# Attention prologue of each batch: later B/C convolution and C·B product, with segment units on swapped PSUM banks

A Trainium2 kernel in raw Bass, reviewed for correctness before it was run.

## The reference

~~~python
import numpy as np
import jax
import jax.numpy as jnp
def _softmax(x, axis=-1):
    return jax.nn.softmax(x, axis=axis)
def _gelu(x):
    return jax.nn.gelu(x, approximate=True)
def _silu(x):
    return jax.nn.silu(x)
def _sigmoid(x):
    return jax.nn.sigmoid(x)
def _layernorm(x, axis=-1, eps=1e-05):
    m = jnp.mean(x, axis=axis, keepdims=True)
    v = jnp.var(x, axis=axis, keepdims=True)
    return (x - m) / jnp.sqrt(v + eps)
def _scatter_add(tgt, idx, src, axis=0):
    return tgt.at[idx].add(src)
def _segment_sum(src, seg, n):
    return jax.ops.segment_sum(src, seg, n)
kernel_name = 'mk_adaln_d1_jaxref_r8_3d2d8e'
def setup_inputs(seed: int=0):
    np.random.seed(seed)
    _w = jnp.asarray
    def _L0_attn_setup():
        import jax, jax.numpy as jnp
        import numpy as np
        B_, S_, E_ = (1, 256, 256)
        NH, P_, N_, G_, K_, CS = (64, 64, 128, 1, 4, 32)
        INTER = NH * P_
        CONV_DIM = INTER + 2 * G_ * N_
        PROJ = INTER + CONV_DIM + NH
        EPS = 1e-05
        def segsum(x):
            L = x.shape[-1]
            i = jnp.arange(L)
            strict = i[:, None] > i[None, :]
            X = jnp.where(strict, x[..., :, None], 0.0)
            S = jnp.cumsum(X, axis=-2)
            return jnp.where(i[:, None] >= i[None, :], S, -jnp.inf)
        key = jax.random.key(seed)
        ks = jax.random.split(key, 6)
        return {'input_states': jax.random.normal(ks[0], (B_, S_, E_), dtype=jnp.float32), 'mask': jnp.ones((B_, 1, S_), dtype=jnp.int32), 'W_in': jax.random.normal(ks[1], (PROJ, E_), dtype=jnp.float32) * 0.02, 'conv_w': jax.random.normal(ks[2], (CONV_DIM, K_), dtype=jnp.float32) * 0.2, 'conv_b': jnp.zeros((CONV_DIM,), dtype=jnp.float32), 'dt_bias': jnp.ones((NH,), dtype=jnp.float32), 'A_log': jnp.log(jnp.arange(1, NH + 1, dtype=jnp.float32)), 'D': jnp.ones((NH,), dtype=jnp.float32), 'norm_w': jnp.ones((INTER,), dtype=jnp.float32), 'W_out': jax.random.normal(ks[3], (E_, INTER), dtype=jnp.float32) * 0.02}
    _L0_attn_in = _L0_attn_setup()
    def _L0_ffn_setup():
        import jax, jax.numpy as jnp
        import numpy as np
        B, S, H = (2, 64, 256)
        E, I, K = (64, 176, 6)
        NS = 2
        SH_I = I * NS
        key = jax.random.key(seed)
        ks = jax.random.split(key, 6)
        s = 0.02
        return {'hidden_states': jax.random.normal(ks[0], (B, S, H), jnp.float32), 'gate_w': jax.random.normal(ks[1], (E, H), jnp.float32) * s, 'experts_w1': jax.random.normal(ks[2], (E, I, H), jnp.float32) * s, 'experts_w2': jax.random.normal(ks[3], (E, H, I), jnp.float32) * s, 'shared_gate_up': jax.random.normal(ks[4], (2 * SH_I, H), jnp.float32) * s, 'shared_down': jax.random.normal(ks[5], (H, SH_I), jnp.float32) * s}
    _L0_ffn_in = _L0_ffn_setup()
    _L0_c = _w((lambda *s: np.random.randn(*s).astype(np.float32) * 0.05)(4, 256))
    _L0_wmod = _w((lambda *s: np.random.randn(*s).astype(np.float32) * 0.05)(256, 6 * 256) * 256 ** (-0.5))
    _d = {'L0_attn_input_states': _L0_attn_in['input_states'], 'L0_attn_mask': _L0_attn_in['mask'], 'L0_attn_W_in': _L0_attn_in['W_in'], 'L0_attn_conv_w': _L0_attn_in['conv_w'], 'L0_attn_conv_b': _L0_attn_in['conv_b'], 'L0_attn_dt_bias': _L0_attn_in['dt_bias'], 'L0_attn_A_log': _L0_attn_in['A_log'], 'L0_attn_D': _L0_attn_in['D'], 'L0_attn_norm_w': _L0_attn_in['norm_w'], 'L0_attn_W_out': _L0_attn_in['W_out'], 'L0_ffn_gate_w': _L0_ffn_in['gate_w'], 'L0_ffn_experts_w1': _L0_ffn_in['experts_w1'], 'L0_ffn_experts_w2': _L0_ffn_in['experts_w2'], 'L0_ffn_shared_gate_up': _L0_ffn_in['shared_gate_up'], 'L0_ffn_shared_down': _L0_ffn_in['shared_down'], 'L0_c': _L0_c, 'L0_wmod': _L0_wmod}
    _x0 = _d['L0_attn_input_states']
    _d['L0_attn_input_states'] = jax.random.normal(jax.random.fold_in(jax.random.key(seed), 1), (4, 512, 256), dtype=_x0.dtype)
    del _x0
    return _d
def reference(L0_attn_input_states, L0_attn_mask, L0_attn_W_in, L0_attn_conv_w, L0_attn_conv_b, L0_attn_dt_bias, L0_attn_A_log, L0_attn_D, L0_attn_norm_w, L0_attn_W_out, L0_ffn_gate_w, L0_ffn_experts_w1, L0_ffn_experts_w2, L0_ffn_shared_gate_up, L0_ffn_shared_down, L0_c, L0_wmod):
    def _L0_attn_ref(input_states, mask, W_in, conv_w, conv_b, dt_bias, A_log, D, norm_w, W_out):
        import jax, jax.numpy as jnp
        import numpy as np
        B_, S_, E_ = (1, 256, 256)
        NH, P_, N_, G_, K_, CS = (64, 64, 128, 1, 4, 32)
        INTER = NH * P_
        CONV_DIM = INTER + 2 * G_ * N_
        PROJ = INTER + CONV_DIM + NH
        EPS = 1e-05
        def segsum(x):
            L = x.shape[-1]
            i = jnp.arange(L)
            strict = i[:, None] > i[None, :]
            X = jnp.where(strict, x[..., :, None], 0.0)
            S = jnp.cumsum(X, axis=-2)
            return jnp.where(i[:, None] >= i[None, :], S, -jnp.inf)
        B, S, E = input_states.shape
        proj = input_states @ W_in.T
        gate = proj[..., :INTER]
        h_BC = proj[..., INTER:INTER + CONV_DIM]
        dt = proj[..., INTER + CONV_DIM:]
        xpad = jnp.pad(h_BC, ((0, 0), (K_ - 1, 0), (0, 0)))
        conv = conv_b
        for i in range(K_):
            conv = conv + xpad[:, i:i + S, :] * conv_w[:, i]
        h_BC = jax.nn.silu(conv)
        hidden = h_BC[..., :INTER]
        Bm = h_BC[..., INTER:INTER + G_ * N_]
        Cm = h_BC[..., INTER + G_ * N_:]
        A = -jnp.exp(A_log)
        dt = jnp.clip(jax.nn.softplus(dt + dt_bias), 0.0)
        Hs = hidden.reshape(B, S, NH, P_).astype(jnp.float32)
        Bm = jnp.tile(Bm.reshape(B, S, G_, N_).astype(jnp.float32), (1, 1, NH // G_, 1))
        Cm = jnp.tile(Cm.reshape(B, S, G_, N_).astype(jnp.float32), (1, 1, NH // G_, 1))
        D_resid = D[None, None, :, None] * Hs
        Hdt = Hs * dt[..., None]
        At = A * dt
        C_ = S // CS
        Hc = Hdt.reshape(B, C_, CS, NH, P_)
        Ac = At.reshape(B, C_, CS, NH)
        Bc = Bm.reshape(B, C_, CS, NH, N_)
        Cc = Cm.reshape(B, C_, CS, NH, N_)
        Ap = jnp.transpose(Ac, (0, 3, 1, 2))
        A_cum = jnp.cumsum(Ap, axis=-1)
        L_tri = jnp.exp(segsum(Ap))
        Gm = jnp.einsum('bclhn,bcshn->bclsh', Cc, Bc)
        M = Gm * jnp.transpose(L_tri, (0, 2, 3, 4, 1))
        Yd = jnp.einsum('bclsh,bcshp->bclhp', M, Hc)
        decay = jnp.exp(A_cum[..., -1:] - A_cum)
        Bd = Bc * jnp.transpose(decay, (0, 2, 3, 1))[..., None]
        states = jnp.einsum('bclhn,bclhp->bchpn', Bd, Hc)
        Sd = jnp.transpose(jnp.exp(A_cum), (0, 2, 3, 1))
        Yoff = jnp.einsum('bclhn,bchpn->bclhp', Cc, states) * Sd[..., None]
        y = (Yd + Yoff).reshape(B, S, NH, P_) + D_resid
        y = y.reshape(B, S, INTER)
        yf = y.astype(jnp.float32) * jax.nn.silu(gate.astype(jnp.float32))
        var = jnp.mean(yf * yf, axis=-1, keepdims=True)
        yn = norm_w * (yf * jax.lax.rsqrt(var + EPS))
        return yn @ W_out.T
    def _L0_ffn_ref(hidden_states, gate_w, experts_w1, experts_w2, shared_gate_up, shared_down):
        import jax, jax.numpy as jnp
        import numpy as np
        B, S, H = (2, 64, 256)
        E, I, K = (64, 176, 6)
        NS = 2
        SH_I = I * NS
        orig_shape = hidden_states.shape
        x = hidden_states.reshape(-1, orig_shape[-1])
        router_logits = x @ gate_w.T
        probs = jax.nn.softmax(router_logits, axis=-1)
        topk_w, topk_idx = jax.lax.top_k(probs, K)
        topk_w = topk_w / jnp.sum(topk_w, axis=-1, keepdims=True)
        combine = jnp.sum(jax.nn.one_hot(topk_idx, E, dtype=x.dtype) * topk_w[..., None], axis=1)
        h = jax.nn.silu(jnp.einsum('th,eih->tei', x, experts_w1))
        y = jnp.einsum('tei,ehi->teh', h, experts_w2)
        routed_out = jnp.einsum('teh,te->th', y, combine)
        gu = x @ shared_gate_up.T
        g, u = jnp.split(gu, 2, axis=-1)
        shared_out = jax.nn.silu(g) * u @ shared_down.T
        return (routed_out + shared_out).reshape(orig_shape)
    x = L0_attn_input_states
    mod = (_silu(L0_c) @ L0_wmod).reshape(L0_c.shape[0], 6, 1, -1)
    sa, ca, ga, sb, cb, gb = (mod[:, 0], mod[:, 1], mod[:, 2], mod[:, 3], mod[:, 4], mod[:, 5])
    ga = (2 * (ga >= 0) - 1) * jnp.maximum(jnp.abs(ga), 0.25)
    gb = (2 * (gb >= 0) - 1) * jnp.maximum(jnp.abs(gb), 0.25)
    h = _layernorm(x, axis=-1) * (1 + ca) + sa
    x = x + ga * _L0_attn_ref(h, L0_attn_mask, L0_attn_W_in, L0_attn_conv_w, L0_attn_conv_b, L0_attn_dt_bias, L0_attn_A_log, L0_attn_D, L0_attn_norm_w, L0_attn_W_out)
    h = _layernorm(x, axis=-1) * (1 + cb) + sb
    x = x + gb * _L0_ffn_ref(h, L0_ffn_gate_w, L0_ffn_experts_w1, L0_ffn_experts_w2, L0_ffn_shared_gate_up, L0_ffn_shared_down)
    return x
_drawn_inputs = setup_inputs
def setup_inputs(seed=0):
    import zlib
    import numpy as np
    out = dict(_drawn_inputs(seed))
    spreads = {'L0_attn_conv_b': (0.0, 0.1),
     'L0_attn_dt_bias': (1.0, 0.6),
     'L0_attn_D': (1.0, 0.2),
     'L0_attn_norm_w': (1.0, 0.2)}
    factors = {'L0_attn_A_log': 8.0,
     'L0_ffn_gate_w': 8.0,
     'L0_ffn_experts_w1': 8.0,
     'L0_ffn_experts_w2': 8.0,
     'L0_ffn_shared_gate_up': 8.0,
     'L0_ffn_shared_down': 8.0}
    for name, (base, spread) in spreads.items():
        noise = np.random.default_rng([zlib.crc32(name.encode()), seed]).standard_normal(out[name].shape)
        drawn = base * np.exp(spread * noise) if base else spread * noise
        out[name] = jnp.asarray(drawn.astype(out[name].dtype))
    for name, factor in factors.items():
        out[name] = (out[name] * factor).astype(out[name].dtype)
    return out
~~~

## The kernel before

This version passed the check below.

Parts that the change does not touch are left out, as marked.

~~~python
from contextlib import ExitStack
import numpy as np
import concourse.bass as bass
from concourse import mybir
P = 128
F32 = mybir.dt.float32
F32R = mybir.dt.float32r
U32 = mybir.dt.uint32
ALU = mybir.AluOpType
ACT = mybir.ActivationFunctionType
AX_X = mybir.AxisListType.X
BATCH, SEQ, EMB = 4, 512, 256
HEADS, HEAD_DIM, STATE, TAPS, CHUNK = 64, 64, 128, 4, 32
INTER = HEADS * HEAD_DIM
EXPERTS, EXP_INNER, TOP_K = 64, 176, 6
SHARED_INNER = 2 * EXP_INNER
EPS = 1e-5
TOKENS = BATCH * SEQ
KE = EMB // P
TILES = SEQ // P
PAIRS = INTER // P
CPT = P // CHUNK
SEG = HEADS * CHUNK
SEG_UNIT = 2 * SEQ
UNITS_PER_TILE = SEG // SEG_UNIT
HPU = SEG_UNIT // CHUNK
IN_COLS = 2 * KE * P
NW_AT, D_AT, TAP_AT = 0, 1, 2
SCALARS = TAP_AT + TAPS + 1
W1_COLS = KE * EXP_INNER
IHALF = EXP_INNER // 2
ECOLS = W1_COLS + 2 * EMB
HALVES = 2
BPH = BATCH // HALVES
SH_CHUNKS = -(-SHARED_INNER // P)
UNITS = SH_CHUNKS * BPH
GTILES = TOKENS // P
ETILES = (TOKENS * TOP_K) // P + EXPERTS
EROWS = ETILES * P
DEEP = 4
ZERO_COLS = EROWS * EMB // (BATCH * PAIRS // 2 * P)
TINY = -1.0
# ... lines 43 to 49 left out
def routing_constants():
    k = np.arange(P)
    return np.concatenate([k[:, None] < k[None, :], (k[:, None] <= k[None, :])[:, :EXPERTS],
                           np.tile(np.arange(ETILES), (P, 1)), np.tile(np.arange(GTILES) * P, (P, 1))], 1).astype(np.float32)
def program(nc, x_t, in_w, out_w, scalars, bc_w, bc_conv, dt_w, dt_bias, a_log, c_t, mod_w, gate_w, shared_w,
            shared_d, expert_w, const, route_const, grouped, outputs, out_t):
    ctx = ExitStack()
    with ctx:
        def sem(name):
            return ctx.enter_context(nc.semaphore(name))
        START = {"wi_lo": 2, "wo_lo": 2, "gate": 2, "y_done": 2, "out_mm": 2, "y_sq": 2, "y_hi": 2, "attn_res": 1,
# ... lines 61 to 65 left out
        def sb(name, shape, dt=F32, on=ctx):
            return on.enter_context(nc.sbuf_tensor(name, shape, dt))
        CONSTS = 4 * P + 2 * CHUNK
# ... lines 69 to 97 left out
        RC = P + EXPERTS + ETILES + GTILES
# ... lines 99 to 204 left out
        bank = [ctx.enter_context(nc.psum_tensor(f"bank{i}", [P, SEQ], F32)) for i in range(8)]
# ... lines 206 to 212 left out
        S = {}
# ... lines 214 to 235 left out
        SETUP = 7 * 16
# ... lines 237 to 300 left out
        def _(pe):
# ... lines 302 to 306 left out
            def norm(phase):
# ... lines 308 to 316 left out
                for b in range(BATCH):
# ... lines 318 to 331 left out
                    for t in range(TILES):
                        i = mm(p_rstd[r % 2][:, t * P:(t + 1) * P], ones, rdiag[:, r % 2, t, :], start=True, stop=True)
                    i.then_inc(S["rstd_mm"], 1)
            def slot(b, j, par, do_in=True, do_mid=True, do_out="mid"):
                g = b * PAIRS + j
                x = bass.ds(b * SEQ, SEQ)
                if do_in:
                    pe.wait_ge(S["wi_lo"], START["wi_lo"] + g + 1)
                    pe.wait_ge(S["taps"], START["taps"] + (TAPS - 1) * g)
                    for k in range(KE):
                        w = slice((KE + k) * P, (KE + k + 1) * P)
                        i = split_mm(p_hid[:, :], wi_hi[:, par, w], wi_lo[:, par, w], h_hi[:, k, x], h_lo[:, k, x],
                                     k == 0, k == KE - 1)
                    i.then_inc(S["hid"], 1)
                if do_mid:
                    q = 1 - par
                    pe.wait_ge(S["silu_x"], g)
# ... lines 349 to 352 left out
                if do_in:
                    pe.wait_ge(S["silu_g"], START["silu_g"] + g)
                    for k in range(KE):
                        w = slice(k * P, (k + 1) * P)
                        i = split_mm(p_gate[:, :], wi_hi[:, par, w], wi_lo[:, par, w], h_hi[:, k, x], h_lo[:, k, x],
                                     k == 0, k == KE - 1)
                    i.then_inc(S["gate"], 1)
                if do_mid:
                    pe.wait_ge(S["xt_done"], START["xt_done"] + g)
                    pe.wait_ge(S["m_done"], g)
                    pe.wait_ge(S["y_skip"], START["y_skip"] + g - 1)
                    for t in range(TILES):
                        for hd in range(2):
                            i = mm(p_y[:, t * P:(t + 1) * P], xt[:, t, hd * HEAD_DIM:hd * HEAD_DIM + P], m[:, t, hd, :],
                                   start=hd == 0, stop=hd == 1)
                    i.then_inc(S["ssm"], 1)
                if do_out:
                    pe.wait_ge(S["y_lo"], g - 1)
                    pe.wait_ge(S["wo_lo"], START["wo_lo"] + g - 1)
                    for k in range(KE):
                        w = slice(k * P, (k + 1) * P)
                        i = split_mm(p_out[k][:, :], wo_hi[:, par, w], wo_lo[:, par, w], y_hi[:, par, :], y_lo[:, par, :],
                                     do_out == "first", do_out == "last")
                    i.then_inc(S["out_mm"], 1)
            pe.wait_ge(S["mod_in"], 3 * 16)
            pe.wait_ge(S["silu_c"], 1)
            for n in range(6 * KE):
                for k in range(KE):
                    i = mm(p_out[0][:, n * BATCH:(n + 1) * BATCH], modw[:, k, n * P:(n + 1) * P], cact[:, k, :],
                           start=k == 0, stop=k == KE - 1)
            i.then_inc(S["mod_mm"], 1)
            pe.wait_ge(S["x_in"], 16 * BATCH)
            norm(0)
            pe.wait_ge(S["setup_lo"], 3)
            pe.wait_ge(S["normed_lo"], BATCH * KE)
            with pe.Fori(0, BATCH) as b:
                x0 = b * SEQ
                pe.wait_ge(S["attn_res"], START["attn_res"] + b * KE)
                x = bass.ds(b * SEQ, SEQ)
                for p, hi, lo, done in ((p_turn, dtw_hi, dtw_lo, "dt_mm"), (p_hid, bcw_hi[:, 0], bcw_lo[:, 0], "bc_mm"),
                                        (p_gate, bcw_hi[:, 1], bcw_lo[:, 1], "bc_mm")):
                    for k in range(KE):
                        i = split_mm(p[:, :], hi[:, k, :], lo[:, k, :], h_hi[:, k, x], h_lo[:, k, x],
                                     k == 0, k == KE - 1)
                    i.then_inc(S[done], 1)
                pe.wait_ge(S["dt_plus"], b + 1)
                for t in range(TILES):
                    i = nc.tensor.transpose(p_y[:, t * P:(t + 1) * P], dt_head[:, t * P:(t + 1) * P], ident)
                i.then_inc(S["dt_turned"], 1)
                pe.wait_ge(S["bc_silu"], 2 * b + 2)
                for t in range(TILES):
                    i = mm(p_out[0][:, t * P:(t + 1) * P], bcf[:, 0, t * P:(t + 1) * P], bcf[:, 1, t * P:(t + 1) * P],
                           start=True, stop=True)
                i.then_inc(S["g_mm"], 1)
                with pe.Fori(0, TILES) as t:
                    for n in range(UNITS_PER_TILE):
                        r = (b * TILES + t) * UNITS_PER_TILE + n
                        pe.wait_ge(S["mov_lo"], r + 1)
                        for c in range(2):
                            pe.wait_ge(S["seg_exp"], START["seg_exp"] + 4 * r + 2 * c - 6)
                            col = slice(c * SEQ, (c + 1) * SEQ)
                            hi, lo = mov_hi[:, n, col], mov_lo[:, n, col]
                            heads = bass.ds(t * HEADS + n * HPU + c * (HPU // 2), HPU // 2)
                            mm(bank[4 * n + c][:, :], later_r, hi, start=True, stop=False)
                            mm(bank[4 * n + c][:, :], later_r, lo, start=False, stop=False)
                            mm(bank[4 * n + c][:, :], ident_r, mask_r[:, None, :].broadcast_to([P, HPU // 2, CHUNK]),
                               start=False, stop=True).then_inc(S["seg_mm"], 1)
                            mm(bank[4 * n + 2 + c][:, :], same_r, hi, start=True, stop=False)
                            mm(bank[4 * n + 2 + c][:, :], same_r, lo, start=False, stop=False)
                            for part_ in (at_hi, at_lo):
                                a = part_[:, :, :].rearrange("p t h -> p (t h)")[:, heads]
                                i = mm(bank[4 * n + 2 + c][:, :], later_r, a[:, :, None].broadcast_to([P, HPU // 2, CHUNK]),
                                       start=False, stop=part_ is at_lo)
                            i.then_inc(S["seg_mm"], 1)
                pe.wait_ge(S["seg_exp"], START["seg_exp"] + 4 * (b + 1) * TILES * UNITS_PER_TILE)
                pe.wait_ge(S["g_done"], 2 * (b + 1))
                slot(b, 0, 0, do_mid=False, do_out="")
                slot(b, 1, 1, do_out="")
                slot(b, 2, 0, do_out="first")
                slot(b, 3, 1)
                with pe.Fori(2, PAIRS // 2) as jj:
                    slot(b, 2 * jj, 0)
                    slot(b, 2 * jj + 1, 1)
                slot(b, PAIRS, 0, do_in=False)
                slot(b, PAIRS + 1, 1, do_in=False, do_mid=False, do_out="last")
                pe.wait_ge(S["ssq_done"], START["ssq_done"] + (b + 1) * PAIRS)
                for t in range(TILES):
                    i = mm(p_hid[:, 8 * t:8 * t + 8], ssq[:, t * P:(t + 1) * P], ones[:, 0:8], start=True, stop=True)
                i.then_inc(S["ssq_mm"], 1)
                pe.wait_ge(S["ssq_wide"], b + 1)
                for t in range(TILES):
                    i = mm(p_gate[:, t * P:(t + 1) * P], ones, rinv_diag[:, t * P:(t + 1) * P], start=True, stop=True)
                i.then_inc(S["rinv_mm"], 1)
            pe.wait_ge(S["attn_res"], START["attn_res"] + BATCH * KE)
            norm(1)
            for b in range(BATCH):
                pe.wait_ge(S["normed_lo"], (BATCH + b + 1) * KE)
                for t in range(TILES):
                    g = b * TILES + t
                    x = slice(g * P, (g + 1) * P)
                    for k in range(KE):
                        i = split_mm(p_logit[g // 8][:, (g % 8) * EXPERTS:(g % 8 + 1) * EXPERTS], h_hi[:, k, x], h_lo[:, k, x],
                                     gatew_hi[:, k, :], gatew_lo[:, k, :], k == 0, k == KE - 1)
            i.then_inc(S["logit"], 1)
            for b in range(BATCH):
                if b >= 1:
                    pe.wait_ge(S["h_copied"], b)
                for t in range(TILES):
                    x = slice(b * SEQ + t * P, b * SEQ + (t + 1) * P)
                    for k in range(KE):
                        o = p_turned[t // 2][:, (t % 2) * EMB + k * P:(t % 2) * EMB + (k + 1) * P]
                        mm(o, h_hi[:, k, x], ident_r, start=True, stop=False)
                        i = mm(o, h_lo[:, k, x], ident_r, start=False, stop=True)
                i.then_inc(S["h_turned"], 1)
            pe.wait_ge(S["taken"], 1)
            pe.wait_ge(S["sum8"], 2)
            for g in (7, 15):
                i = mm(p_count[0:EXPERTS, 0:8], sum8[:, g, :], ones[:, 0:8], start=g == 7, stop=g == 15)
            i.then_inc(S["count_mm"], 1)
            pe.wait_ge(S["earlier"], 3)
            for n in range(2):
                o = p_rank[n][:, :].rearrange("p (t e) -> p t e", t=8)
                mm(o, before_r[:, :], taken_r[:, 8 * n:8 * n + 8, :], start=True, stop=False)
                i = mm(o, ones[:, :], earlier[:, 8 * n:8 * n + 8, :], start=False, stop=True)
            i.then_inc(S["rank_mm"], 1)
            pe.wait_ge(S["tiles_done"], 1)
            mm(p_offset[:, 0:EXPERTS], tiles_row[0:EXPERTS, :], before[0:EXPERTS, 0:EXPERTS], start=True, stop=True)
            mm(p_offset[0:EXPERTS, EXPERTS:EXPERTS + 8], upto_e[0:EXPERTS, :], tiles_row[0:EXPERTS, 0:8],
               start=True, stop=True).then_inc(S["offset_mm"], 1)
            pe.wait_ge(S["passed"], 1)
            mm(p_owner[:, 0:ETILES], ones[0:EXPERTS, :], passed[0:EXPERTS, :], start=True, stop=True)\
                .then_inc(S["owner_mm"], 1)
            pe.wait_ge(S["setup_lo"], 5)
            pe.wait_ge(S["h_copied"], BATCH)
            pe.wait_ge(S["owners"], 1)
            def down(u, w_hi, w_lo, rows, q, first=False, last=False):
                hi, lo = hw_hi[0:rows, q, :], hw_lo[0:rows, q, :]
                pe.wait_ge(S["hw_hi"], START["hw_hi"] + u + 1)
                for k in range(KE):
                    w = slice(k * P, (k + 1) * P)
                    mm(p_moe[q * KE + k][:, :], w_hi[0:rows, w], hi, start=first, stop=False)
                    mm(p_moe[q * KE + k][:, :], w_lo[0:rows, w], hi, start=False, stop=False)
                pe.wait_ge(S["weighted"], START["weighted"] + u + 1)
                for k in range(KE):
                    i = mm(p_moe[q * KE + k][:, :], w_hi[0:rows, k * P:(k + 1) * P], lo, start=False, stop=last)
                i.then_inc(S["expert_mm"], 1)
            with pe.Fori(0, HALVES) as hf:
# ... lines 500 to 517 left out
                SU = SH_CHUNKS * BPH
# ... lines 519 to 542 left out
            def second(n, r):
# ... lines 544 to 552 left out
                i.then_inc(S["second_mm"], 1)
            def step(n, r, before_it=True, ahead=True):
                if ahead:
                    turn(n + (r + 2) // DEEP, (r + 2) % DEEP)
# ... lines 557 to 580 left out
        def _(act):
# ... lines 582 to 584 left out
            act.wait_ge(S["mod_in"], 3 * 16)
            f(cact[:, :, :], cvec[:, :, :], ACT.Silu).then_inc(S["silu_c"], 1)
            f(consts_r[:, :], consts[:, 0:3 * P + 2 * CHUNK], ACT.Identity).then_inc(S["consts_cast"], 1)
            act.wait_ge(S["setup"], SETUP)
            for dst, src in ((dtw_hi, dtw), (bcw_hi, bcw), (gatew_hi, gatew)):
                high(dst[:], src[:]).then_inc(S["setup_hi"], 1)
            f(aexp[:, :], alog[:, :], ACT.Exp).then_inc(S["aneg_exp"], 1)
            def norm(phase):
                def square(b):
# ... lines 594 to 615 left out
            def take_in(b, j, par):
# ... lines 617 to 619 left out
                high(wi_hi[:, par, :], wi[:, par, :]).then_inc(S["wi_hi"], 1)
            def slot(b, j, par, do_in=True, next_in=True, take_out=True, finish=True):
                g = b * PAIRS + j
                if finish:
# ... lines 624 to 627 left out
                if do_in:
                    def col(at_):
                        return scal[:, bass.ds(j, 1), at_:at_ + 1].rearrange("p a n -> p (a n)")
                    act.wait_ge(S["hid"], g + 1)
                    f(acc[:, par, :], p_hid[:, :], ACT.Identity, bias=col(TAP_AT + TAPS),
                      scale=col(TAP_AT + TAPS - 1)).then_inc(S["tap0"], 1)
                if finish:
                    act.wait_ge(S["ssq_done"], START["ssq_done"] + g - 2)
                    f(ysq[:, :], y[:, par, :], ACT.Square).then_inc(S["y_sq"], 1)
                if next_in:
                    take_in(b, j + 1, 1 - par)
                if do_in:
                    act.wait_ge(S["gate"], START["gate"] + g + 1)
                    f(gs[:, par, :], p_gate[:, :], ACT.Silu).then_inc(S["silu_g"], 1)
                    act.wait_ge(S["taps"], START["taps"] + (TAPS - 1) * (g + 1))
                    f(xf[:, par, :], acc[:, par, :], ACT.Silu).then_inc(S["silu_x"], 1)
                if take_out:
                    q = 1 - par
                    act.wait_ge(S[f"wo{q}"], 8 * (g - 1 - q) + 16)
                    act.wait_ge(S["out_mm"], START["out_mm"] + g - 2)
                    high(wo_hi[:, q, :], wo[:, q, :]).then_inc(S["wo_hi"], 1)
            act.wait_ge(S["mod_chain"], 10)
            norm(0)
            with act.Fori(0, BATCH) as b:
                act.wait_ge(S["z_done"], 2 * b + 2)
                f(zexp[:, :], zabs[:, :], ACT.Exp, scale=-1.0).then_inc(S["dt_exp"], 1)
                act.wait_ge(S["dt_exp"], b + 1)
                f(zln[:, :], zexp[:, :], ACT.Ln, bias=1.0).then_inc(S["dt_ln"], 1)
                for n, p in enumerate((p_hid, p_gate)):
                    act.wait_ge(S["bc_mm"], 2 * b + n + 1)
                    f(bcacc[:, n, :], p[:, :], ACT.Identity, bias=bcc[:, n, TAPS:TAPS + 1],
                      scale=bcc[:, n, TAPS - 1:TAPS]).then_inc(S["bc_tap0"], 1)
                act.wait_ge(S["at_done"], b + 1)
                high(at_hi[:, :, :], at[:, :, :]).then_inc(S["at_split_hi"], 1)
                act.wait_ge(S["bc_taps"], 2 * (TAPS - 1) * (b + 1))
                for n in range(2):
                    f(bcf[:, n, :], bcacc[:, n, :], ACT.Silu).then_inc(S["bc_silu"], 1)
                with act.Fori(0, TILES) as t:
                    for n in range(UNITS_PER_TILE):
                        r = (b * TILES + t) * UNITS_PER_TILE + n
                        act.wait_ge(S["seg_done"], START["seg_done"] + r - 1)
                        for c in range(2):
                            act.wait_ge(S["seg_mm"], START["seg_mm"] + 4 * r + 2 * c + 2)
                            f(e1[:, n, c * SEQ:(c + 1) * SEQ], bank[4 * n + c][:, :], ACT.Exp).then_inc(S["seg_exp"], 1)
                            f(e2[:, n, c * SEQ:(c + 1) * SEQ], bank[4 * n + 2 + c][:, :], ACT.Exp).then_inc(S["seg_exp"], 1)
                take_in(b, 0, 0)
                act.wait_ge(S["seg_done"], START["seg_done"] + (b + 1) * TILES * UNITS_PER_TILE)
                slot(b, 0, 0, take_out=False, finish=False)
                slot(b, 1, 1, finish=False)
                with act.Fori(1, PAIRS // 2 - 1) as jj:
                    slot(b, 2 * jj, 0)
                    slot(b, 2 * jj + 1, 1)
                slot(b, PAIRS - 2, 0)
                slot(b, PAIRS - 1, 1, next_in=False)
                slot(b, PAIRS, 0, do_in=False, next_in=False)
                slot(b, PAIRS + 1, 1, do_in=False, next_in=False, take_out=False)
                act.wait_ge(S["ssq_var"], b + 1)
                f(rms, ms, ACT.Sqrt).then_inc(S["ssq_std"], 1)
            act.wait_ge(S["attn_res"], START["attn_res"] + BATCH * KE)
            norm(1)
            act.wait_ge(S["ffn_in"], 3 * 16)
            act.wait_ge(S["setup_raw"], 3)
            f(before_r[:, :], before, ACT.Identity).then_inc(S["setup_hi"], 1)
            for dst, src in ((shw_hi, shw), (shd_hi, shd)):
                high(dst[:], src[:]).then_inc(S["setup_hi"], 1)
            act.wait_ge(S["lsub_done"], 2)
            f(lexp[:, :, :], lsub[:, :, :], ACT.Exp).then_inc(S["lexp_done"], 1)
            for b in range(BATCH):
                act.wait_ge(S["h_turned"], b + 1)
                for n in range(2):
                    i = f(ht[:, b * TILES + 2 * n:b * TILES + 2 * n + 2, :], p_turned[n][:, :].rearrange("p (t n) -> p t n", t=2),
                          ACT.Identity)
                i.then_inc(S["h_copied"], 1)
            def unit(u, q, rows=P):
                act.wait_ge(S["inner"], u + 1)
                act.wait_ge(S["weighted"], START["weighted"] + u - 1)
                f(hs[0:rows, q, :], p_inner[q][0:rows, :], ACT.Silu).then_inc(S["inner_silu"], 1)
                act.wait_ge(S["prod"], u + 1)
                act.wait_ge(S["expert_mm"], START["expert_mm"] + u - 1)
# ... lines 707 to 715 left out
            def rows_in(n, r):
# ... lines 717 to 719 left out
                high(xe_hi[:, r, :], p_x[r % 2][:, 0:EMB]).then_inc(S["x_hi"], 1)
            def step(n, r, ahead1=True, ahead=True):
                i_ = DEEP * n + r
                if ahead1:
# ... lines 724 to 727 left out
                act.wait_ge(S["first_mm"], START["first_mm"] + i_ + 1)
                f(hid[0:IHALF, r % 2, :], p_first[r % 2][0:IHALF, 0:2 * P], ACT.Silu).then_inc(S["hid_silu"], 1)
                act.wait_ge(S["second_mm"], START["second_mm"] + i_ - 1)
                act.wait_ge(S["hid_silu"], START["hid_silu"] + i_ + 1)
# ... lines 732 to 741 left out
        def _(dve):
            v = nc.vector
            def low(dst, src, hi):
                return v.tensor_tensor(dst, src, hi.bitcast(F32), ALU.subtract)
            for n, (name, credit) in enumerate(START.items()):
                v.memset(start[:, n:n + 1], 0.0).then_inc(S[name], credit)
            v.memset(zeros_out[:, :], 0.0).then_inc(S["zeros_set"], 1)
            dve.wait_ge(S["setup"], SETUP)
            dve.wait_ge(S["setup_hi"], 3)
            for dst, src, hi in ((dtw_lo, dtw, dtw_hi), (bcw_lo, bcw, bcw_hi), (gatew_lo, gatew, gatew_hi)):
                low(dst[:], src[:], hi[:]).then_inc(S["setup_lo"], 1)
            dve.wait_ge(S["mod_mm"], 1)
            v.tensor_copy(mod[:, :, :], p_out[0][:, 0:6 * KE * BATCH].rearrange("p (n b) -> p n b", b=BATCH))\
# ... lines 755 to 778 left out
            def norm(phase):
# ... lines 780 to 790 left out
                for b in range(BATCH):
# ... lines 792 to 804 left out
                    v.tensor_tensor(rdiag[:, r % 2], ident[:, None, :].broadcast_to([P, TILES, P]),
                                    rstd[:, r % 2, :, None].broadcast_to([P, TILES, P]), ALU.mult).then_inc(S["rstd_wide"], 1)
                    if b + 1 < BATCH:
                        centre(b + 1)
                    dve.wait_ge(S["rstd_mm"], r + 1)
                    dve.wait_ge(S["squared"], r + 1)
                    v.tensor_tensor(xc[:, r % 2], xc[:, r % 2], p_rstd[r % 2][:, None, :].broadcast_to([P, KE, SEQ]),
                                    ALU.mult).then_inc(S["xhat"], 1)
                split(BATCH - 1, phase)
# ... lines 814 to 819 left out
            def tap(d, dst, src, taps, done, base):
                if d > 1:
                    dve.wait_ge(S[done], START.get(done, 0) + base + d - 1)
                v.scalar_tensor_tensor(dst[:, d:], src[:, 0:SEQ - d], taps(TAPS - 1 - d), dst[:, d:],
                                       ALU.mult, ALU.add).then_inc(S[done], 1)
            def conv(dst, src, taps, done, base):
                for d in range(1, TAPS):
                    tap(d, dst, src, taps, done, base)
            def moving(b, t, n):
                r = (b * TILES + t) * UNITS_PER_TILE + n
                dve.wait_ge(S["seg_mm"], START["seg_mm"] + 4 * (r - 1))
                a = at[:, :, :].rearrange("p t h -> p (t h)")[:, bass.ds(t * HEADS + n * HPU, HPU)]
                v.tensor_tensor(mov_hi[:, n, :].rearrange("p (h l) -> p h l", l=CHUNK),
                                a[:, :, None].broadcast_to([P, HPU, CHUNK]),
                                upto[:, None, :].broadcast_to([P, HPU, CHUNK]), ALU.mult).then_inc(S["mov_hi"], 1)
            def segments(b, t, n):
                r = (b * TILES + t) * UNITS_PER_TILE + n
                dve.wait_ge(S["seg_exp"], START["seg_exp"] + 4 * (r + 1))
                J = PAIRS // UNITS_PER_TILE
                out = el[:, n * J:(n + 1) * J, bass.ds(t, 1), :, :].rearrange("p j a h l -> p j (a h l)")
                v.tensor_tensor(out, e1[:, n, :].rearrange("p (j n) -> p j n", j=J),
                                e2[:, n, :].rearrange("p (j n) -> p j n", j=J), ALU.add).then_inc(S["seg_done"], 1)
            def slot(b, j, par, do_in=True, do_mid=True, finish=True):
                g = b * PAIRS + j
                q = 1 - par
                def col(pair, at_):
                    return scal[:, bass.ds(pair, 1), at_:at_ + 1].rearrange("p a n -> p (a n)")
                if do_mid:
                    dve.wait_ge(S["ssm"], START["ssm"] + g - 1)
                    e = el[:, bass.ds(j - 1, 1), :, :, :].rearrange("p a t h l -> p (a t h) l")
                    v.tensor_tensor(m[:, :, :, :].rearrange("p t h (r l) -> p (t h) r l", l=CHUNK),
                                    e[:, :, None, :].broadcast_to([P, TILES * 2, CPT, CHUNK]),
                                    gmask[:, :, :, :].rearrange("p t h (r l) -> p (t h) r l", l=CHUNK), ALU.mult)\
                        .then_inc(S["m_done"], 1)
                    dve.wait_ge(S["turned"], g)
                    d = dt[:, :, bass.ds(2 * (j - 1), 2)]
                    v.tensor_tensor(xt[:, :, :].rearrange("p t (a n) -> p t a n", a=3)[:, :, 0:3:2, :],
                                    p_turn[:, :].rearrange("p (t a n) -> p t a n", t=TILES, a=2),
                                    d[:, :, :, None].broadcast_to([P, TILES, 2, HEAD_DIM]), ALU.mult)\
                        .then_inc(S["xt_done"], 1)
                if do_in:
                    dve.wait_ge(S["tap0"], g + 1)
                    tap(1, acc[:, par, :], p_hid, lambda n: col(j, TAP_AT + n), "taps", (TAPS - 1) * g)
                if finish:
                    dve.wait_ge(S["y_hi"], START["y_hi"] + g - 1)
                    dve.wait_ge(S["out_mm"], START["out_mm"] + g - 3)
                    v.scalar_tensor_tensor(y_lo[:, par, :], y[:, par, :], col(j - 2, NW_AT), y_hi[:, par, :].bitcast(F32),
                                           ALU.mult, ALU.subtract).then_inc(S["y_lo"], 1)
                if do_in:
                    for d in range(2, TAPS):
                        tap(d, acc[:, par, :], p_hid, lambda n: col(j, TAP_AT + n), "taps", (TAPS - 1) * g)
                if do_mid:
                    dve.wait_ge(S["ssm"], START["ssm"] + g)
                    v.scalar_tensor_tensor(yt[:, :], xf[:, q, :], col(j - 1, D_AT), p_y[:, :], ALU.mult, ALU.add)\
                        .then_inc(S["y_skip"], 1)
                    dve.wait_ge(S["y_skip"], START["y_skip"] + g)
                    dve.wait_ge(S["y_sq"], START["y_sq"] + g - 2)
                    v.tensor_tensor(y[:, q, :], yt[:, :], gs[:, q, :], ALU.mult).then_inc(S["y_done"], 1)
            norm(0)
            v.memset(xt[:, :, :], 0.0).then_inc(S["aneg_done"], 1)
            with dve.Fori(0, BATCH) as b:
                dve.wait_ge(S["dt_mm"], b + 1)
                v.tensor_scalar(z[:, :], p_turn[:, :], dtb[:, 0:1], None, ALU.add).then_inc(S["z_done"], 1)
                dve.wait_ge(S["z_done"], 2 * b + 1)
                v.scalar_tensor_tensor(zabs[:, :], z[:, :], -1.0, z[:, :], ALU.mult, ALU.max).then_inc(S["z_done"], 1)
                dve.wait_ge(S["dt_ln"], b + 1)
                v.scalar_tensor_tensor(dt_head[:, :], z[:, :], 0.0, zln[:, :], ALU.max, ALU.add)\
                    .then_inc(S["dt_plus"], 1)
                for n, p in enumerate((p_hid, p_gate)):
                    dve.wait_ge(S["bc_tap0"], 2 * b + n + 1)
                    conv(bcacc[:, n, :], p, lambda i, n=n: bcc[:, n, i:i + 1], "bc_taps", (TAPS - 1) * (2 * b + n))
                dve.wait_ge(S["dt_turned"], b + 1)
                v.tensor_copy(dt[:, :, :], p_y[:, :].rearrange("p (t h) -> p t h", t=TILES)[:, :, 0:HEADS])\
                    .then_inc(S["dt_done"], 1)
                dve.wait_ge(S["dt_done"], b + 1)
                v.tensor_tensor(at[:, :, :], dt[:, :, :], aneg[:, None, :].broadcast_to([P, TILES, HEADS]), ALU.mult)\
                    .then_inc(S["at_done"], 1)
                dve.wait_ge(S["at_split_hi"], b + 1)
                low(at_lo[:, :, :], at[:, :, :], at_hi[:, :, :]).then_inc(S["at_split_lo"], 1)
                dve.wait_ge(S["g_mm"], b + 1)
                for hd in range(2):
                    v.tensor_tensor(gmask[:, :, hd, :], p_out[0][:, :].rearrange("p (t l) -> p t l", t=TILES),
                                    same[:, None, :].broadcast_to([P, TILES, P]), ALU.mult).then_inc(S["g_done"], 1)
                moving(b, 0, 0)
                moving(b, 0, 1)
                with dve.Fori(0, TILES - 1) as t:
                    for n in range(UNITS_PER_TILE):
                        moving(b, t + 1, n)
                        segments(b, t, n)
                segments(b, TILES - 1, 0)
                segments(b, TILES - 1, 1)
                dve.wait_ge(S["seg_done"], START["seg_done"] + (b + 1) * TILES * UNITS_PER_TILE)
                slot(b, 0, 0, do_mid=False, finish=False)
                slot(b, 1, 1, finish=False)
                with dve.Fori(1, PAIRS // 2) as jj:
                    slot(b, 2 * jj, 0)
                    slot(b, 2 * jj + 1, 1)
                slot(b, PAIRS, 0, do_in=False)
                slot(b, PAIRS + 1, 1, do_in=False, do_mid=False)
                dve.wait_ge(S["ssq_mm"], START["ssq_mm"] + b + 1)
                v.tensor_scalar(ms, by_token(p_hid), 1.0 / INTER, EPS, ALU.mult, ALU.add).then_inc(S["ssq_var"], 1)
                dve.wait_ge(S["ssq_std"], b + 1)
                v.reciprocal(rinv, rms).then_inc(S["ssq_inv"], 1)
                dve.wait_ge(S["ssq_inv"], b + 1)
                v.tensor_tensor(rinv_diag.rearrange("p (t n) -> p t n", t=TILES), ident[:, None, :].broadcast_to([P, TILES, P]),
                                rinv[:, :, None].broadcast_to([P, TILES, P]), ALU.mult).then_inc(S["ssq_wide"], 1)
                dve.wait_ge(S["out_mm"], START["out_mm"] + (b + 1) * PAIRS)
                for k in range(KE):
                    v.tensor_scalar(attn[:, k, :], p_out[k][:, :], modcol(2, k, b), None, ALU.mult)\
                        .then_inc(S["attn_scaled"], 1)
                dve.wait_ge(S["rinv_mm"], b + 1)
                dve.wait_ge(S["attn_scaled"], (2 * b + 1) * KE)
                for k in range(KE):
                    v.tensor_tensor(attn[:, k, :], attn[:, k, :], p_gate[:, :], ALU.mult).then_inc(S["attn_scaled"], 1)
                dve.wait_ge(S["attn_scaled"], (2 * b + 2) * KE)
                for k in range(KE):
                    xs = x_all[:, k, bass.ds(b * SEQ, SEQ)]
                    v.tensor_tensor(xs, attn[:, k, :], xs, ALU.add)\
# ... lines 938 to 941 left out
            dve.wait_ge(S["setup_hi"], 6)
            for dst, src, hi in ((shw_lo, shw, shw_hi), (shd_lo, shd, shd_hi)):
                low(dst[:], src[:], hi[:]).then_inc(S["setup_lo"], 1)
            chain = [0]
            def step(i):
# ... lines 947 to 949 left out
            def wide(a):
                return a[:, :, None].broadcast_to([P, GTILES, EXPERTS])
            dve.wait_ge(S["logit"], 1)
            logits = [p[:, :].rearrange("p (t e) -> p t e", t=8) for p in p_logit]
# ... lines 954 to 956 left out
            for n in range(2):
                v.tensor_tensor(lsub[:, 8 * n:8 * n + 8, :], logits[n],
                                lmax[:, 8 * n:8 * n + 8, None].broadcast_to([P, 8, EXPERTS]), ALU.subtract)\
                    .then_inc(S["lsub_done"], 1)
            dve.wait_ge(S["lexp_done"], 1)
# ... lines 962 to 1053 left out
            def row_out(n, r):
# ... lines 1055 to 1057 left out
                v.tensor_copy(y_rows[:, r, :], p_row[r % 2][:, 0:EMB]).then_inc(S["row_done"], 1)
            def step(n, r, before_it=True, ahead=True, ahead2=True):
                if ahead2:
                    rows_in(n + (r + 2) // DEEP, (r + 2) % DEEP)
# ... lines 1062 to 1099 left out
        def _(pool):
            g_ = nc.gpsimd
            def low(dst, src, hi):
                return g_.tensor_tensor(dst, src, hi.bitcast(F32), ALU.subtract)
            def take_in(b, j, par):
                g = b * PAIRS + j
                pool.wait_ge(S["wi_hi"], g + 1)
                low(wi_lo[:, par, :], wi[:, par, :], wi_hi[:, par, :]).then_inc(S["wi_lo"], 1)
            def slot(b, j, par, next_in=True, take_out=True, finish=True):
                g = b * PAIRS + j
                if finish:
# ... lines 1111 to 1156 left out
            def send(g, use, par):
# ... lines 1158 to 1160 left out
                g_.tensor_tensor(h_send[:, par, :].rearrange("p (k n) -> p k n", k=KE), h_tile.rearrange("p (k n) -> p k n", k=KE),
                                 ones[:, None, :].broadcast_to([P, KE, P]), ALU.mult).then_inc(S["row_at"], 1)
                row_numbers(g, par)
                pool.wait_ge(S["row_at"], 3 * g + 2)
# ... lines 1165 to 1173 left out
            def load_rows(n, h):
                pool.wait_ge(S["x_turned"], START["x_turned"] + DEEP * n + 2 * h - 2)
                pool.dma_start(x_rows[:, 2 * h:2 * h + 2, :], tile_pair(grouped_rows, n, h)).then_inc(S[f"x_in{h}"], 16)
            def take(n, r, more=True):
                pool.wait_ge(S["w_hi"], DEEP * n + r + 1)
                w = slice(0, W1_COLS)
# ... lines 1180 to 1204 left out
def kernel(L0_attn_input_states, L0_attn_mask, L0_attn_W_in, L0_attn_conv_w, L0_attn_conv_b, L0_attn_dt_bias,
# ... lines 1206 to 1246 left out
    args = [nc.dram_tensor(n, a.shape, F32, kind="ExternalInput").ap() for n, a in arrays.items()]
    out = nc.dram_tensor("out_t", (P, KE, TOKENS), F32, kind="ExternalOutput").ap()
    grouped = nc.dram_tensor("grouped", (EROWS * EMB,), F32).ap()
    outputs = nc.dram_tensor("outputs", (EROWS, EMB), F32).ap()
# ... lines 1251 to 1254 left out
~~~

## The change

The segment matmuls of a batch need only the dt path, so the change takes the B/C convolution, its SiLU and the C·B product off their critical path. VectorE builds the first two moving operands before it runs the B/C taps. The even segment units now use banks 4–7, so they can start while the taps still read `p_hid` and `p_gate`. The SiLU, the product and `gmask` move to the start of the pair pipeline, around slots 0 and 1, just before their first use.

~~~diff
--- before.py
+++ after.py
@@ -398,37 +398,39 @@
                 pe.wait_ge(S["dt_plus"], b + 1)
                 for t in range(TILES):
                     i = nc.tensor.transpose(p_y[:, t * P:(t + 1) * P], dt_head[:, t * P:(t + 1) * P], ident)
                 i.then_inc(S["dt_turned"], 1)
-                pe.wait_ge(S["bc_silu"], 2 * b + 2)
-                for t in range(TILES):
-                    i = mm(p_out[0][:, t * P:(t + 1) * P], bcf[:, 0, t * P:(t + 1) * P], bcf[:, 1, t * P:(t + 1) * P],
-                           start=True, stop=True)
-                i.then_inc(S["g_mm"], 1)
                 with pe.Fori(0, TILES) as t:
                     for n in range(UNITS_PER_TILE):
                         r = (b * TILES + t) * UNITS_PER_TILE + n
+                        if n == 1:
+                            pe.wait_ge(S["bc_taps"], 2 * (TAPS - 1) * (b + 1))
                         pe.wait_ge(S["mov_lo"], r + 1)
                         for c in range(2):
                             pe.wait_ge(S["seg_exp"], START["seg_exp"] + 4 * r + 2 * c - 6)
                             col = slice(c * SEQ, (c + 1) * SEQ)
                             hi, lo = mov_hi[:, n, col], mov_lo[:, n, col]
                             heads = bass.ds(t * HEADS + n * HPU + c * (HPU // 2), HPU // 2)
-                            mm(bank[4 * n + c][:, :], later_r, hi, start=True, stop=False)
-                            mm(bank[4 * n + c][:, :], later_r, lo, start=False, stop=False)
-                            mm(bank[4 * n + c][:, :], ident_r, mask_r[:, None, :].broadcast_to([P, HPU // 2, CHUNK]),
+                            mm(bank[4 * (1 - n) + c][:, :], later_r, hi, start=True, stop=False)
+                            mm(bank[4 * (1 - n) + c][:, :], later_r, lo, start=False, stop=False)
+                            mm(bank[4 * (1 - n) + c][:, :], ident_r, mask_r[:, None, :].broadcast_to([P, HPU // 2, CHUNK]),
                                start=False, stop=True).then_inc(S["seg_mm"], 1)
-                            mm(bank[4 * n + 2 + c][:, :], same_r, hi, start=True, stop=False)
-                            mm(bank[4 * n + 2 + c][:, :], same_r, lo, start=False, stop=False)
+                            mm(bank[4 * (1 - n) + 2 + c][:, :], same_r, hi, start=True, stop=False)
+                            mm(bank[4 * (1 - n) + 2 + c][:, :], same_r, lo, start=False, stop=False)
                             for part_ in (at_hi, at_lo):
                                 a = part_[:, :, :].rearrange("p t h -> p (t h)")[:, heads]
-                                i = mm(bank[4 * n + 2 + c][:, :], later_r, a[:, :, None].broadcast_to([P, HPU // 2, CHUNK]),
+                                i = mm(bank[4 * (1 - n) + 2 + c][:, :], later_r, a[:, :, None].broadcast_to([P, HPU // 2, CHUNK]),
                                        start=False, stop=part_ is at_lo)
                             i.then_inc(S["seg_mm"], 1)
                 pe.wait_ge(S["seg_exp"], START["seg_exp"] + 4 * (b + 1) * TILES * UNITS_PER_TILE)
+                slot(b, 0, 0, do_mid=False, do_out="")
+                pe.wait_ge(S["bc_silu"], 2 * b + 2)
+                for t in range(TILES):
+                    i = mm(p_out[0][:, t * P:(t + 1) * P], bcf[:, 0, t * P:(t + 1) * P], bcf[:, 1, t * P:(t + 1) * P],
+                           start=True, stop=True)
+                i.then_inc(S["g_mm"], 1)
+                slot(b, 1, 1, do_out="")
                 pe.wait_ge(S["g_done"], 2 * (b + 1))
-                slot(b, 0, 0, do_mid=False, do_out="")
-                slot(b, 1, 1, do_out="")
                 slot(b, 2, 0, do_out="first")
                 slot(b, 3, 1)
                 with pe.Fori(2, PAIRS // 2) as jj:
                     slot(b, 2 * jj, 0)
@@ -658,20 +660,20 @@
                     f(bcacc[:, n, :], p[:, :], ACT.Identity, bias=bcc[:, n, TAPS:TAPS + 1],
                       scale=bcc[:, n, TAPS - 1:TAPS]).then_inc(S["bc_tap0"], 1)
                 act.wait_ge(S["at_done"], b + 1)
                 high(at_hi[:, :, :], at[:, :, :]).then_inc(S["at_split_hi"], 1)
-                act.wait_ge(S["bc_taps"], 2 * (TAPS - 1) * (b + 1))
-                for n in range(2):
-                    f(bcf[:, n, :], bcacc[:, n, :], ACT.Silu).then_inc(S["bc_silu"], 1)
                 with act.Fori(0, TILES) as t:
                     for n in range(UNITS_PER_TILE):
                         r = (b * TILES + t) * UNITS_PER_TILE + n
                         act.wait_ge(S["seg_done"], START["seg_done"] + r - 1)
                         for c in range(2):
                             act.wait_ge(S["seg_mm"], START["seg_mm"] + 4 * r + 2 * c + 2)
-                            f(e1[:, n, c * SEQ:(c + 1) * SEQ], bank[4 * n + c][:, :], ACT.Exp).then_inc(S["seg_exp"], 1)
-                            f(e2[:, n, c * SEQ:(c + 1) * SEQ], bank[4 * n + 2 + c][:, :], ACT.Exp).then_inc(S["seg_exp"], 1)
+                            f(e1[:, n, c * SEQ:(c + 1) * SEQ], bank[4 * (1 - n) + c][:, :], ACT.Exp).then_inc(S["seg_exp"], 1)
+                            f(e2[:, n, c * SEQ:(c + 1) * SEQ], bank[4 * (1 - n) + 2 + c][:, :], ACT.Exp).then_inc(S["seg_exp"], 1)
                 take_in(b, 0, 0)
+                act.wait_ge(S["bc_taps"], 2 * (TAPS - 1) * (b + 1))
+                for n in range(2):
+                    f(bcf[:, n, :], bcacc[:, n, :], ACT.Silu).then_inc(S["bc_silu"], 1)
                 act.wait_ge(S["seg_done"], START["seg_done"] + (b + 1) * TILES * UNITS_PER_TILE)
                 slot(b, 0, 0, take_out=False, finish=False)
                 slot(b, 1, 1, finish=False)
                 with act.Fori(1, PAIRS // 2 - 1) as jj:
@@ -884,33 +886,34 @@
                 v.scalar_tensor_tensor(zabs[:, :], z[:, :], -1.0, z[:, :], ALU.mult, ALU.max).then_inc(S["z_done"], 1)
                 dve.wait_ge(S["dt_ln"], b + 1)
                 v.scalar_tensor_tensor(dt_head[:, :], z[:, :], 0.0, zln[:, :], ALU.max, ALU.add)\
                     .then_inc(S["dt_plus"], 1)
-                for n, p in enumerate((p_hid, p_gate)):
-                    dve.wait_ge(S["bc_tap0"], 2 * b + n + 1)
-                    conv(bcacc[:, n, :], p, lambda i, n=n: bcc[:, n, i:i + 1], "bc_taps", (TAPS - 1) * (2 * b + n))
                 dve.wait_ge(S["dt_turned"], b + 1)
                 v.tensor_copy(dt[:, :, :], p_y[:, :].rearrange("p (t h) -> p t h", t=TILES)[:, :, 0:HEADS])\
                     .then_inc(S["dt_done"], 1)
                 dve.wait_ge(S["dt_done"], b + 1)
                 v.tensor_tensor(at[:, :, :], dt[:, :, :], aneg[:, None, :].broadcast_to([P, TILES, HEADS]), ALU.mult)\
                     .then_inc(S["at_done"], 1)
                 dve.wait_ge(S["at_split_hi"], b + 1)
                 low(at_lo[:, :, :], at[:, :, :], at_hi[:, :, :]).then_inc(S["at_split_lo"], 1)
-                dve.wait_ge(S["g_mm"], b + 1)
-                for hd in range(2):
-                    v.tensor_tensor(gmask[:, :, hd, :], p_out[0][:, :].rearrange("p (t l) -> p t l", t=TILES),
-                                    same[:, None, :].broadcast_to([P, TILES, P]), ALU.mult).then_inc(S["g_done"], 1)
                 moving(b, 0, 0)
                 moving(b, 0, 1)
+                for n, p in enumerate((p_hid, p_gate)):
+                    dve.wait_ge(S["bc_tap0"], 2 * b + n + 1)
+                    conv(bcacc[:, n, :], p, lambda i, n=n: bcc[:, n, i:i + 1], "bc_taps", (TAPS - 1) * (2 * b + n))
                 with dve.Fori(0, TILES - 1) as t:
                     for n in range(UNITS_PER_TILE):
                         moving(b, t + 1, n)
                         segments(b, t, n)
                 segments(b, TILES - 1, 0)
                 segments(b, TILES - 1, 1)
                 dve.wait_ge(S["seg_done"], START["seg_done"] + (b + 1) * TILES * UNITS_PER_TILE)
                 slot(b, 0, 0, do_mid=False, finish=False)
+                dve.wait_ge(S["g_mm"], b + 1)
+                for hd in range(2):
+                    v.tensor_tensor(gmask[:, :, hd, :], p_out[0][:, :].rearrange("p (t l) -> p t l", t=TILES),
+                                    same[:, None, :].broadcast_to([P, TILES, P]), ALU.mult).then_inc(S["g_done"], 1)
+                dve.wait_ge(S["g_done"], 2 * (b + 1))
                 slot(b, 1, 1, finish=False)
                 with dve.Fori(1, PAIRS // 2) as jj:
                     slot(b, 2 * jj, 0)
                     slot(b, 2 * jj + 1, 1)
~~~

## The check

The check is the build for the chip, then a run in the instruction-level simulator with its race detector on. The run must end, and the outputs must be finite and agree with the reference within bounds. The ways it can end:

A. it passes
B. a data race: two accesses to the same memory (SBUF, PSUM or DRAM) that nothing orders, a PSUM bank conflict among them
C. a semaphore race: a wait that different increments can meet, or an increment or clear that is not ordered with a wait and can change what the wait sees
D. deadlock or hang: instructions wait on each other for ever, whether the build finds the cycle, the simulator stops, or the run times out
E. NaN or inf turns up in an output or on the way
F. wrong values: finite, but they differ from the reference by more than the check allows
G. a read of memory that was never written or still holds another tile's data, or an access out of bounds
H. the build refuses the kernel: no space, an operand or instruction that the hardware rules do not allow, or a check of the builder such as low-precision accumulation
I. the chip stops the program with an error

## The review, before the run

**PSUM, first segment unit (least trust).** Previously the taps came before `moving(b, 0, 0)` on VectorE, so `mov_lo` implied that `p_hid` and `p_gate` had been read. That no longer holds. Unit n=0 now writes banks 4–7 with only `mov_lo >= r + 1` and an old `seg_exp` count behind it. Unit n=1 writes banks 0–3 after `pe.wait_ge(S["bc_taps"], 2 * (TAPS - 1) * (b + 1))`. This is safe only if `p_hid` and `p_gate` both lie in banks 0–3. The alias lines are left out, but the swap `4 * (1 - n)` makes sense only with that layout.

The count is right. `conv` gives 3 increments for each of two halves, 6 per batch, and only VectorE raises `bc_taps`. ScalarE's `bc_tap0` reads are covered too, because each half's first tap waits for `bc_tap0`.

**Other readers of those banks.**
- `p_turn`: the `z` read leads through `dt_plus`, on which PE waits.
- `p_y`: the dt copy leads through `dt_done`, `at_done`, `at_split_hi`, `mov_hi` and `mov_lo`.
- `p_out` of the previous batch: `attn_res` at the top of the loop.
- Norm and modulation banks: `normed_lo >= BATCH * KE` before the first batch.

**Bank reuse between units.** Unit r, half c waits for `4r + 2c - 6`, which equals 4(r−2)+2c+2, the exps of unit r−2 on the same banks. ScalarE's reads use the same `4 * (1 - n)` mapping, with e1 from offset c and e2 from 2+c. Parity is unchanged.

**C·B product.** PE has waited for every `seg_exp`, so `p_out[0]` is free. `bc_silu >= 2b + 2` orders `bcf`. VectorE waits for `g_mm >= b + 1`, writes both halves of `gmask`, then waits for `g_done >= 2(b + 1)` before `slot(b, 1, 1)` reads it. PE next writes `p_out[0]` in slot 2 with `do_out="first"`, after its own `g_done` wait. Slots 0 and 1 have `do_out=""`. PE's p_y matmuls in slot 1 are held by `m_done >= g`.

**Deadlock, traced for one batch.** ScalarE does both `bc_tap0` before waiting for `at_done`, so the taps can run after the two moving operands. `moving(b, 0, 1)` waits for 4·8b segment increments, all from earlier batches. PE unit 0 needs nothing from the taps; unit 1 needs taps that need nothing from unit 1.

After the units, ScalarE does `take_in(b, 0, 0)` and the SiLUs before its slot 0. PE slot 0 needs `wi_lo`, earlier `taps` and `silu_g`; PE then finds `bc_silu`. VectorE slot 0 needs `tap0`, fed by `hid`, and then `g_mm`, which PE issues after slot 0's gate matmuls. Of VectorE's work after the units, ScalarE's `silu_x` needs only slot 0. No cycle appears.

**Buffer reuse.** `bcacc` is rewritten in the next batch after the SiLU read it, ordered through `bc_silu`, PE and later waits. `bcf` is rewritten after the previous `g_mm` went through VectorE to `z_done`. The previous batch's reads of `gmask` precede `attn_res`, so they lead to this `g_mm`. `at_hi` still reaches PE through VectorE's `at_split_hi` wait. The ordering of `at_lo` before `mov_hi` is as before.

**Semaphores.** No clears and no new incrementers. `bc_taps`, `bc_silu`, `g_mm` and `g_done` are waited with the former totals. PE now waits for `bc_taps` on every trip of t, which passes at once after the first.

**Build and numerics.** `n` is a Python integer and the wait expression already existed on ScalarE. Apart from the swapped banks, operands, shapes, start/stop flags and arithmetic are unchanged. Apart from the swapped banks, tiles, dtypes and indices are the same, and the waits keep each read behind its write, so no new unwritten read appears.

Remaining doubt lies in the alias lines and in the Pool program, if it depended on the old position of `g_done`.

A 0.88, B 0.05, C 0.01, D 0.03, E 0.005, F 0.01, G 0.005, H 0.01, I 0.00

Forecast: A

## The result

The version passed the check.

## An earlier try

An earlier version of this change failed with a data race:

~~~text
RaceCondition: Single-core race (core 0)
READ(gmask) without proper synchronization with prior op WRITE(gmask) which is DVE instruction #120, but this READ is only synchronized with DVE instructions through #118.
Prior Instruction I-2941 : DVE TensorTensor wait:S[g_mm]>=R[DVE_tmp_2764] out=[dt.float32@gmask_set:[[1024, 128], [256, 4], [1, 128]]] in=[dt.float32@bank4_set:[[512, 128], [1, 512]], dt.float32@consts_set+256:[[576, 128], [0, 4], [1, 128]]] op=AluOpType.mult  update:S[g_done]++1
Current Instruction I-2944 : DVE TensorTensor wait:S[ssm]>=R[DVE_tmp_2926] out=[dt.float32@m_set:[[1024, 128], [1, 1024]]] in=[dt.float32@el_set:[[8192, 128], [32, 8], [0, 4], [1, 32]], dt.float32@gmask_set:[[1024, 128], [1, 1024]]] op=AluOpType.mult  update:S[m_done]++1
~~~

From that version to this one:

~~~diff
--- before.py
+++ after.py
@@ -906,18 +906,19 @@
                         segments(b, t, n)
                 segments(b, TILES - 1, 0)
                 segments(b, TILES - 1, 1)
                 dve.wait_ge(S["seg_done"], START["seg_done"] + (b + 1) * TILES * UNITS_PER_TILE)
                 slot(b, 0, 0, do_mid=False, finish=False)
                 dve.wait_ge(S["g_mm"], b + 1)
                 for hd in range(2):
                     v.tensor_tensor(gmask[:, :, hd, :], p_out[0][:, :].rearrange("p (t l) -> p t l", t=TILES),
                                     same[:, None, :].broadcast_to([P, TILES, P]), ALU.mult).then_inc(S["g_done"], 1)
+                dve.wait_ge(S["g_done"], 2 * (b + 1))
                 slot(b, 1, 1, finish=False)
                 with dve.Fori(1, PAIRS // 2) as jj:
                     slot(b, 2 * jj, 0)
                     slot(b, 2 * jj + 1, 1)
                 slot(b, PAIRS, 0, do_in=False)
                 slot(b, PAIRS + 1, 1, do_in=False, do_mid=False)
                 dve.wait_ge(S["ssq_mm"], START["ssq_mm"] + b + 1)
                 v.tensor_scalar(ms, by_token(p_hid), 1.0 / INTER, EPS, ALU.mult, ALU.add).then_inc(S["ssq_var"], 1)
                 dve.wait_ge(S["ssq_std"], b + 1)
~~~

## Which parts matter

Each of these was run through the same check:

- the change without its part at lines 662 to 674 (from `act.wait_ge(S["bc_taps"], 2 * (TAPS - 1) * (b + 1))`) of the kernel before: failed with a data race ("PsumBankConflict: PSUM bank conflict (core 0): Activation READ(bank0) and the earlier PE WRITE(bank0) both use PSUM bank 0, partitions 0-31, and nothing orders them: the earlier instruction is PE instruction #119 and engine Activation is only synchronized with PE instructions through #109. Two engines may not access one 2048-byte PSUM bank within the same 32-partition quadrant at the same time, reads included and whether or not their bytes overlap (here partitions 0-127 on PE and 0-127 on Activation): the bank is one single-ported RAM per partition and t")
- the change without its part at lines 899 to 913 (from `dve.wait_ge(S["g_mm"], b + 1)`) of the kernel before: deadlocked ("DeadlockException: Deadlock detected! / simulate(): machine quiescent with 9 timeline(s) still parked — deadlock: /   core 0 I-2049: parked on SemWait { wait: SyncWait { sync_type: semaphore, id: 146, ant_name: Some("seg_mm"), wait_mode: sem_ge_reg, wait_value: None, wait_reg: Some("Activation_tmp_2046") }, receive_overhead_ns: 8 }")

## Why

**The C·B product and `gmask`.** The race text shows the `gmask` multiply reading `bank4_set`, so `p_out[0]` is bank 4. Bank 4 now belongs to segment units with n=0. PE issues the product only after its `seg_exp` wait for every unit of the batch, so the bank is free by then. `bc_silu >= 2 * b + 2` orders the `bcf` operands, and `g_mm >= b + 1` orders VectorE's read.

**The same-engine wait, which an earlier try decides.** That try differed only by the missing `dve.wait_ge(S["g_done"], 2 * (b + 1))`. It failed with a race between VectorE's write of `gmask` and VectorE's own later read, which was synchronised only through instruction #118, while the write was #120.

In the kernel before, PE waited for `g_done` ahead of its slot 0. VectorE's own `seg_done` wait just before slot 0 counts its later segment work and so already covered the `gmask` writes; its `tap0` wait in slot 0 also carried the order back through `hid`, PE and ScalarE. The change moves VectorE's `gmask` writes after its slot 0, so behind that `seg_done` wait and that `tap0` wait, and PE's wait after slot 1; that cut both paths. Program order on VectorE did not replace it. With 2 increments per batch, `2 * (b + 1)` covers both halves.

**Bank mapping.** Both engines must name the same bank for the same unit. PE writes `bank[4 * (1 - n) + c]` and ScalarE's Exps read the same expression. The run without ScalarE's part kept the old reads, and the SiLUs in their old place, and failed: ScalarE read bank 0 while synchronised with PE only through #109, and the PE write was #119. The `seg_mm` count says that a unit is done, not which bank holds it.

**Early start of unit 0.** VectorE now builds both moving operands before the B/C taps, so `mov_lo` no longer implies that `p_hid` and `p_gate` have been read. Units with n=1 use banks 0–3 and wait for `bc_taps >= 2 * (TAPS - 1) * (b + 1)`. That is six increments per batch, three for each of two halves. Without this wait, PE could overwrite a bank under the taps (not run). The first unit of a batch has no such wait ahead of it, so `p_hid` and `p_gate` must lie outside banks 4–7. The alias lines are left out. The clean run supports this placement, since the detector does report unordered use of a bank.

**Order of the waits.** VectorE now asks for `g_mm` after its segment work, and PE raises `g_mm` after its segment matmuls, so the two agree. The run without VectorE's part from line 899 kept `g_mm` ahead of `moving(b, 0, 0)`. In code order, VectorE then stands at `g_mm` before it writes any moving operand. PE stands at `mov_lo` in its first unit, ahead of the product that raises `g_mm`. ScalarE, parked on `seg_mm`, fits this.

By the line numbers, that run also lost the taps altogether, because their removal at 888 stayed and their new place lay in the part left out. So it does not isolate the `g_mm` wait. The missing taps alone would have stopped PE at its `bc_taps` wait in the second unit (not run).

**Reuse between units.** PE's wait at `4 * r + 2 * c - 6` equals 4(r−2)+2c+2, the Exps of the unit two earlier on the same banks. The swap leaves that parity alone.

**Not settled.** No run removed the `bc_taps` wait on PE or the moved `g_done` wait on PE. The latter guards `p_out[0]` before slot 2, though `m_done` in slot 1 appears to imply it already. The code that raises `mov_lo` is not printed.

## On a chip

The check reports no timing, so whether the prologue is shorter on a chip is open; nothing shown settles it. The Trainium skill's PSUM page says that colliding accesses to one bank and quadrant raise an error and can return wrong data, so a chip run rests on the same waits that the detector accepted.

## The review in hindsight

The forecast was right. The deciding step was the `gmask` one: "writes both halves of `gmask`, then waits for `g_done >= 2(b + 1)` before `slot(b, 1, 1)` reads it". That is exactly the line whose absence made the earlier try race.

The review listed the wait without saying why it had become necessary. The old order followed from VectorE's own `seg_done` wait ahead of slot 0 and also ran from PE's `g_done` wait through `hid` and `tap0`; the change moves PE's wait past slot 1 and the `gmask` writes past both the `seg_done` wait and the `tap0` wait of slot 0. Naming the lost paths would have turned a passing check into a reason.

It also matched ScalarE's bank expression to PE's, which the first partial run confirms as essential. It traced VectorE, PE and ScalarE for a cycle, and the second partial run deadlocked with the VectorE part left out. Its least-trusted place, the placement of `p_hid` and `p_gate`, depended on lines not printed, and it stated that condition openly.

## What to carry to other kernels

When a wait on one engine, or a write that it covers, is moved later, list what other engines got from that wait indirectly; a write and a later read on VectorE may have been ordered only through that path and then need a wait or an explicit drain between them. When buffers swap banks, change writer and reader together, because a semaphore count does not say which bank was written. When a producer moves behind a loop, move the consumer's wait behind the work that feeds that loop.
